# A change to a kernel

A Trainium2 kernel in raw Bass. Each change is traced through the code before it is run; then its result is given, and at the end why.

## The inputs

The reference program's inputs, by name, type and shape:

~~~text
x: float32 [128, 128, 128]
adj: float32 [128, 128]
L0_gnn_edge_bias: float32 [128, 128]
L0_gnn_gate_weight: float32 [128, 1]
L0_gnn_bias_gate: float32 [128, 1]
L0_gnn_out_edge_bias: float32 [128, 128]
L0_gnn_out_gate_weight: float32 [128, 1]
L0_gnn_out_bias_gate: float32 [128, 1]
L0_gnn_loop_gate: float32 [128, 1]
L0_ffn_Wg: float32 [128, 8]
L0_ffn_bg: float32 [8]
L0_ffn_W1: float32 [8, 128, 512]
L0_ffn_b1: float32 [8, 512]
L0_ffn_W2: float32 [8, 512, 128]
L0_ffn_b2: float32 [8, 128]
~~~

## The kernel

This version passes the check below. Parts that the changes do not touch are left out, as marked.

~~~python
from contextlib import ExitStack
import concourse.bass as bass
from concourse import mybir
F32 = mybir.dt.float32
F32R = mybir.dt.float32r
BF16 = mybir.dt.bfloat16
I32 = mybir.dt.int32
U32 = mybir.dt.uint32
ALU = mybir.AluOpType
ACT = mybir.ActivationFunctionType
AX_X = mybir.AxisListType.X
P = 128
G = 8
E = 8
EPS = 1e-5
RSQRT_SEED = float(0x5F3759DF)
TILE = 256
BLK = TILE // P
ROW = 2 * P + 4
W_AT, NEXT_AT, TOKEN_AT = 2 * P, 2 * P + 2, 2 * P + 3
PASSES = 2
NREG = PASSES * E
BIG = float(1 << 23)
class Turn:
    def __init__(self, group, step, unroll, total):
        self.group, self.step, self.unroll, self.total = group, step, unroll, total
        self.index = group * unroll + step
    def back(self, n):
        return Turn(self.group, self.step - n, self.unroll, self.total)
    def on(self, n):
        return Turn(self.group, self.step + n, self.unroll, self.total)
    def slot(self, ring):
        assert self.unroll % ring == 0
        return self.step % ring
    @property
    def real(self):
        return not isinstance(self.index, int) or 0 <= self.index < self.total
def wait_turn(eng, sem, each, turn, more):
    value = turn.group * (each * turn.unroll) + (each * turn.step + more)
    if not isinstance(value, int) or value > 0:
        eng.wait_ge(sem, value)
def wait_slot(eng, sems, each, turn, more):
    ring = len(sems)
    s = turn.slot(ring)
    wait_turn(eng, sems[s], each, Turn(turn.group, (turn.step - s) // ring, turn.unroll // ring, 0), more)
def turns(eng, unroll, total, body, spans):
    k = 0
    for first, last in spans:
        while k < first * unroll:
            body(Turn(k // unroll, k % unroll, unroll, total))
            k += 1
        with eng.Fori(first, last) as g:
            for s in range(unroll):
                body(Turn(g, s, unroll, total))
        k = last * unroll
    return k
def wait_apart(eng, holds, sem, each, turn, more):
    value = turn.group * (each * turn.unroll) + (each * turn.step + more)
    if isinstance(value, int):
        eng.wait_ge(sem, value)
    else:
        eng.to_reg(value)
        eng.wait_ge(holds, 1)
        eng.wait_ge(sem, value)
class Own:
    def __init__(self, eng, sem):
        self.eng, self.sem, self.n = eng, sem, 0
    def __call__(self, ins):
        ins.then_inc(self.sem, 1)
        self.n += 1
        return self.n
    def sync(self, until=None):
        until = self.n if until is None else until
        if until > 0:
            self.eng.wait_ge(self.sem, until)
def program(nc, x, adj, edge_bias, gate_weight, bias_gate, out_edge_bias, out_gate_weight,
            out_bias_gate, loop_gate, Wg, bg, W1, b1, W2, b2, out):
    NB, N, D = x.shape
    H = W1.shape[2]
    assert N == P and D == P and NB % (4 * G) == 0 and W1.shape[0] == E
    FC = H // P
    CHUNKS = NB // G
    TOKENS = NB * N
    NU = TOKENS // TILE + E - 2
    UNITS = PASSES * NU
    HIGH = (E - 2) * TOKENS
    NROWS = 2 * (E - 1) * TOKENS + TILE
    UA, UT = 4, 16
    WR, BR, GR, AHEAD = 2, 8, 16, 4
    EARLY = 2 * AHEAD
    PART = CHUNKS - 4
    RING = 5
    assert CHUNKS % UA == 0 and E == 8 and NU <= P and 16 * NROWS < 1 << 24
    LAG = 6
    TURNS = CHUNKS + LAG
    CUT = NU // UT
    UNIT_SPANS = [(1, CUT), (CUT + 1, UNITS // UT)]
    LOAD_SPANS = [(1, CUT), (CUT + 1, UNITS // UT)]
    def unit_at(k):
        return Turn(k // UT, k % UT, UT, UNITS)
    w_dram = nc.dram_tensor("w_split", (E, 2, P, 2 * H), F32).ap()
    b_dram = nc.dram_tensor("biases", (E, P, FC + 1), F32).ap()
    rows = nc.dram_tensor("rows", (NROWS, ROW), F32).ap()
    x_by_node = x.rearrange("b n d -> n b d")
    out_rows = out.rearrange("b n d -> (b n) d")
    with ExitStack() as ctx:
        def sb(name, shape, dt=F32):
            return ctx.enter_context(nc.sbuf_tensor(name, list(shape), dt))
        def sem(name):
            return ctx.enter_context(nc.semaphore(name))
        bank = ctx.enter_context(nc.psum_tensor("bank", [P, 8, 512], F32))
        ident = sb("ident", [P, P])
        ident_r = sb("ident_r", [P, P], F32R)
        before = sb("before", [P, P], BF16)
# ... lines 115 to 129 left out
        adj_in = sb("adj_in", [P, P])
        adj_out = sb("adj_out", [P, P])
        eb = sb("eb", [P, 2, P])
        eb_hi = sb("eb_hi", [P, 2, 4, P], F32R)
        eb_lo = sb("eb_lo", [P, 2, 4, P], F32R)
        gate_w = sb("gate_w", [P, 3])
        gate_b = sb("gate_b", [P, 2])
        wg_s = sb("wg_s", [P, E])
        bg_s = sb("bg_s", [P, E])
        xs = sb("xs", [P, 4, G, D])
        hs = sb("hs", [P, 2, G, D])
        row = sb("row", [P, RING, G, ROW])
        row_i = row[:].bitcast(I32)
        hT = sb("hT", [P, G, P])
        h2T = sb("h2T", [P, G, P])
# ... lines 145 to 152 left out
        logit = sb("logit", [P, G, E])
        top = sb("top", [P, G, 8])
        top_at = sb("top_at", [P, G, 8], U32)
        rt = sb("rt", [P, 3, G])
        pair = sb("pair", [P, PASSES, G])
        margin = sb("margin", [P, G])
        hot = sb("hot", [P, NREG, G + 1], BF16)
        count = sb("count", [P, NREG, G + 1], BF16)
        ranked = sb("ranked", [P, NREG, G])
        slot_low = sb("slot_low", [P, RING, G], I32)
        cls = sb("cls", [P, 6, PASSES, E])
        cls_i = sb("cls_i", [P, 2, PASSES, E], I32)
        begun = sb("begun", [P, 3, PASSES, E])
# ... lines 166 to 204 left out
        w_hi = [w_up[:, k] for k in range(E // 2)] + [held[:, k] for held in (w1_t, w2_t) for k in range(WR)]
        zero = ends_rep[:].rearrange("p i k t -> p (i k t)")[:, 0:ROW]
        ps_t = bank[:, 0:2, :].rearrange("p k (g m) -> p k g m", g=4)
        ps_in = bank[:, 2:4, :].rearrange("p k (g m) -> p k g m", g=4)
        ps_out = bank[:, 4:6, :].rearrange("p k (g m) -> p k g m", g=4)
        ps_gate = bank[:, 6, 0:4 * G].rearrange("p (g k) -> p g k", k=4)
        ps_logit = bank[:, 6, 64:64 + G * E].rearrange("p (g e) -> p g e", e=E)
        ps_rank = bank[:, 7, 64:64 + NREG * G].rearrange("p (c g) -> p c g", g=G)
        ps_tot = bank[:, 7, 0:NREG].rearrange("p (k e) -> p k e", e=E)
        ps_part = bank[:, 7, NREG:2 * NREG].rearrange("p (k e) -> p k e", e=E)
        ps_table = bank[0:32, 5, 0:P]
        ps_ends = bank[:, 4, :].rearrange("p (i k t) -> p i k t", i=2, k=PASSES)
        ps_h = [bank[:, 2 * s:2 * s + 2, :].rearrange("p k (c m) -> p (k c) m", m=TILE) for s in range(2)]
# ... lines 218 to 222 left out
        s_small = sem("small_inputs_loaded")
# ... lines 224 to 228 left out
        s_adj = sem("adj_matrices_ready")
        s_x = [sem(f"x_loaded{i}") for i in range(4)]
        s_norms = sem("norms_ready")
        s_h = sem("h_ready")
        s_ht_ps = sem("hT_in_psum")
        s_ht = sem("hT_copied")
        s_gate = sem("gates_in_psum")
        s_prod = sem("products_in_psum")
        s_sig = sem("sigmoids_ready")
# ... lines 238 to 242 left out
        s_h2t = sem("h2T_copied")
        s_logit = sem("logits_in_psum")
        s_lsum = sem("logits_read")
        s_margin = sem("margins_ready")
        s_rw = sem("row_weights_ready")
        s_hot = sem("counts_of_chunk_ready")
        s_rank = sem("ranks_in_psum")
        s_slot = sem("rows_placed")
        s_row = [sem(f"row_scattered{i}") for i in range(4)]
        s_late = [sem(f"late_row_scattered{i}") for i in range(CHUNKS - PART)]
        s_land = sem("late_chunks_landed")
        s_dve = sem("dve_own")
        s_pool = sem("pool_own")
        s_tot = sem("totals_in_psum")
# ... lines 257 to 285 left out
        N_CONST = 18
        block = ctx.enter_context(nc.Block())
        @block.sync
        def _(sp):
            def load_x(t):
                if t.real:
                    wait_turn(sp, s_x1, 1, t.back(4), 1)
                    b = t.index * G
                    sp.dma_start(xs[:, t.slot(4)], x_by_node[:, bass.ds(b, G), :]).then_inc(s_x[t.slot(4)], 16)
            def load_w(k):
                layer, e = k // (E // 2), 2 * (k % (E // 2))
                if layer == 0:
                    sp.dma_start(w_raw[k], W1[e:e + 2].rearrange("e p h -> p e h")).then_inc(s_wl[k], 16)
                else:
                    for i in range(2):
                        sp.dma_start(w_raw[k][:, i].rearrange("p (c d) -> p c d", c=FC),
                                     W2[e + i].rearrange("(c p) d -> p c d", p=P)).then_inc(s_wl[k], 16)
            def split_at(k):
                layer, e = k // (E // 2), 2 * (k % (E // 2))
                return w_dram[e:e + 2, layer].rearrange("e p h -> p e h")
            def store_hi(k):
                sp.wait_ge(s_whi, k + 1)
                sp.dma_start(split_at(k)[:, :, 0:H], w_hi[k].bitcast(F32)).then_inc(s_ws, 16)
            def store_lo(k):
                sp.wait_ge(s_wlo, k + 1)
                sp.dma_start(split_at(k)[:, :, H:2 * H], w_raw[k]).then_inc(s_wlo_out if k < 4 else s_ws, 16)
            def chunk_of(k):
                return Turn(k // UA, k % UA, UA, CHUNKS)
            def clear(first, until):
                for c in range(first, until):
                    sp.dma_start(rows[c * TOKENS:c * TOKENS + TILE].rearrange("(p j) k -> p j k", j=BLK),
                                 zero.unsqueeze(1).to_broadcast([P, BLK, ROW])).then_inc(s_blank, 16)
            def biases(first, until):
                with nc.allow_non_contiguous_dma(reason="biases, once"):
                    for e in range(first, until):
                        sp.dma_start(b_dram[e, :, 0:FC], b1[e].rearrange("(c p) -> p c", p=P)).then_inc(s_bias, 16)
# ... lines 322 to 356 left out
            for k in range(WR):
                for layer, dst in enumerate((w1_t, w2_t)):
                    sp.dma_start(dst[:, k].bitcast(F32).rearrange("p k h -> p (k h)"), w_dram[0, layer]).then_inc(s_pre, 16)
            sp.wait_ge(s_blank, 16 * 2 * (E - 1))
            sp.wait_ge(s_pre, 16 * 2 * WR)
            sp.wait_ge(s_tab, 1)
            MOST = 16 * (NROWS - 2 * TILE) + 2 * E - 1
            def entries(column, first, n, most, least=0):
                _, values = nc.values_load_multi_w_load_instructions(
                    table[column:column + 1, bass.ds(first, n)], engines=[mybir.EngineType.SP], min_val=least, max_val=most,
                    skip_runtime_bounds_check_because="VectorE makes the table's entries from counts that lie in these bounds")
                return values
            def codes(first, n):
                k = int(not isinstance(first, int) or first >= NU)
                return entries(k, first - k * NU, n, MOST)
            def rows_in(t, both):
                if t.real:
                    at = sp.snap(both >> 4, min_val=0, max_val=NROWS - TILE)
                    g = t.slot(GR)
                    wait_slot(sp, s_out, 16 * BLK, t, 0)
                    sp.dma_start(got[:, g].rearrange("p j k -> p (j k)"),
                                 rows[bass.ds(at, TILE)].rearrange("(p j) k -> p (j k)", j=BLK)).then_inc(s_got[g], 16)
# ... lines 379 to 394 left out
            def biases_in(t, code_):
                if t.real:
                    new = sp.snap(code_ & 7, min_val=0, max_val=E - 1)
                    k = t.slot(BR)
                    wait_turn(sp, s_y, 1, t, 1 - BR)
                    sp.dma_start(b_t[:, k], b_dram[bass.ds(new, 1)].rearrange("a p k -> (a p) k")).then_inc(s_bt[k], 16)
            def step(t, now, then, rows_too=True):
                if then is not None:
                    layer_in(t.on(1), then, 0)
                    biases_in(t.on(1), then)
                layer_in(t, now, 1)
                if rows_too:
                    rows_in(t.on(AHEAD), now)
# ... lines 408 to 412 left out
                def ready(k):
                    if k == AHEAD:
                        sp.wait_ge(s_land, 2)
                    sp.wait_ge(s_land, least[k] & 7)
# ... lines 417 to 445 left out
            def group(g, k):
                now = entries(k, g * UT - k * NU, UT + 1, MOST)
                for i in range(UT):
                    step(Turn(g, i, UT, UNITS), now[i], now[i + 1])
            def written_out(first, until):
                n = min(until + 1, (first // NU + 1) * NU) - first
                now = codes(first, n)
                for k in range(first, until):
                    i = k - first
                    step(unit_at(k), now[i], now[i + 1] if i + 1 < n else None, rows_too=k + AHEAD < NU or k >= NU)
# ... lines 456 to 493 left out
            def scatter_rows(t):
                if t.real:
                    wait_turn(pool, s_slot, 1, t, 1)
                    wait_turn(pool, s_rw, 1, t, 1)
                    r = t.index % RING
                    landing = s_row[t.index % 4] if t.index < PART else s_late[t.index - PART]
                    for b in range(G):
                        pool.indirect_dma_start(out=rows, out_offset=bass.IndirectOffsetOnAxis(ap=slot_low[:, r, b:b + 1], axis=0),
                                                in_=row[:, r, b, :], in_offset=None, bounds_check=NROWS - 1,
                                                oob_is_err=False).then_inc(landing, 16)
            def split_lo(k):
                pool.wait_ge(s_whi, k + 1)
                for e in range(2):
                    last = pool.tensor_tensor(w_raw[k][:, e].bitcast(F32R), w_raw[k][:, e], w_hi[k][:, e].bitcast(F32), ALU.subtract)
                last.then_inc(s_wlo, 1)
# ... lines 509 to 518 left out
            def landed(t):
                g = t.slot(GR)
                wait_apart(pool, s_const, s_out[g], 16 * BLK,
                           Turn(t.group, (t.step - g) // GR, t.unroll // GR, UNITS // GR), 16 * BLK)
                pool.sem_inc(s_landed, 1)
# ... lines 524 to 548 left out
        def _(act):
# ... lines 550 to 557 left out
            def split_hi(k):
                act.wait_ge(s_wl[k], 16 if k < E // 2 else 32)
                for e in range(2):
                    last = act.activation(w_hi[k][:, e], w_raw[k][:, e], ACT.Copy)
                last.then_inc(s_whi, 1)
            def gates(t):
                if t.real:
                    if isinstance(t.index, int) and t.index == 0:
                        act.wait_ge(s_small, 16 * 9)
                    wait_turn(act, s_gate, 1, t, 1)
                    wait_turn(act, s_tout, 2, t, -2)
                    for k in range(3):
                        bias = gate_b[:, k:k + 1] if k < 2 else 0.0
                        last = act.activation(sig[:, t.slot(2), k, :], ps_gate[:, :, k], ACT.Sigmoid, bias=bias)
                    last.then_inc(s_sig, 1)
            def times_in(t, halves):
                if t.real:
                    wait_turn(act, s_sig, 1, t, 1)
                    for k in halves:
                        wait_turn(act, s_prod, 2, t, k + 1)
                        wait_turn(act, s_tout, 2, t, k - 1)
                        for b in range(4 * k, 4 * k + 4):
                            last = act.activation(t_in[:, b, :], ps_in[:, k, b % 4, :], ACT.Copy, scale=sig[:, t.slot(2), 0, b:b + 1])
                        last.then_inc(s_tin, 1)
            def norm1(t, turn_):
                if t.real:
                    wait_turn(act, s_norms, 1, turn_, 0)
                    wait_turn(act, s_prod, 2, t, -2)
                    wait_turn(act, s_tout, 2, t, -2)
                    for b in range(G):
                        last = act.activation(hs[:, t.slot(2), b, :], xs[:, t.slot(4), b, :], ACT.Identity,
                                              scale=rstd[:, 0, b:b + 1], bias=shift[:, 0, b:b + 1])
                        if b % 4 == 3:
                            last.then_inc(s_h, 1)
            def norm2(t, turn_):
                if t.real:
                    wait_turn(act, s_norms, 1, turn_, 0)
                    for b in range(G):
                        last = act.activation(row[:, t.index % RING, b, 0:P], row[:, t.index % RING, b, P:2 * P], ACT.Identity,
                                              scale=rstd[:, 1, b:b + 1], bias=shift[:, 1, b:b + 1])
                        if b % 4 == 3:
                            last.then_inc(s_h2, 1)
            def copy_t(t, s_from, s_done_, dst, s_free):
                if t.real:
                    wait_turn(act, s_free, 1, t, 0)
                    for k in range(2):
                        wait_turn(act, s_from, 2, t, k + 1)
                        act.activation(dst[:, 4 * k:4 * k + 4, :], ps_t[:, k], ACT.Copy).then_inc(s_done_, 1)
            def row_weights(t):
                if t.real:
                    wait_turn(act, s_margin, 1, t, 1)
                    act.activation(row[:, t.index % RING, :, W_AT], margin[:], ACT.Sigmoid)
                    act.activation(row[:, t.index % RING, :, W_AT + 1], margin[:], ACT.Sigmoid, scale=-1.0).then_inc(s_rw, 1)
            def turn(t):
                norm1(t.back(1), t)
                norm2(t.back(4), t)
                times_in(t.back(2), [0])
                copy_t(t.back(1), s_ht_ps, s_ht, hT, s_gate)
                times_in(t.back(2), [1])
                row_weights(t.back(5))
                gates(t.back(1))
                copy_t(t.back(4), s_h2t_ps, s_h2t, h2T, s_logit)
                if isinstance(t.index, int) and 1 <= t.index <= 4:
                    for k in range(2 * t.index - 2, 2 * t.index):
                        split_hi(k)
            act.wait_ge(s_const, N_CONST)
            act.activation(warm[:], start_f[:], ACT.Sigmoid)
            act.activation(ident_r[:], ident[:], ACT.Copy).then_inc(s_adj, 1)
            for k in range(TURNS):
                turn(Turn(k // UA, k % UA, UA, CHUNKS))
            act.activation(warm[:], start_f[:], ACT.Gelu)
            def tile_hi(t):
                if t.real:
                    wait_turn(act, s_xt, 1, t, 1)
                    act.activation(in_hi[:, t.slot(2)], ps_x, ACT.Copy).then_inc(s_inhi, 1)
            def gelu(t):
                s, w = t.slot(2), t.slot(BR)
                wait_turn(act, s_hlo, 1, t, -1)
                wait_slot(act, s_bt, 16, t, 16)
                for c in range(FC):
                    if c % 2 == 0:
                        wait_turn(act, s_mm1, 2, t, c // 2 + 1)
                    last = act.activation(act_f[:, s, c, :], ps_h[s][:, c, :], ACT.Gelu, bias=b_t[:, w, c:c + 1])
                last.then_inc(s_act, 1)
            def copy_y(t):
                if t.real:
                    s, w = t.slot(2), t.slot(BR)
                    wait_turn(act, s_mm2, 1, t, 1)
                    wait_turn(act, s_o, 1, t, -1)
                    act.activation(y_t[:, s, :], ps_y[s], ACT.Identity, bias=b_t[:, w, FC:FC + 1]).then_inc(s_y, 1)
            def step(t):
                gelu(t)
                tile_hi(t.on(2))
                copy_y(t.back(1))
# ... lines 652 to 658 left out
        def _(dve):
# ... lines 660 to 666 left out
            def matrices():
# ... lines 668 to 677 left out
                own.sync()
                dve.tensor_copy(adj_in[:], tmp_m[:, 0, :]).then_inc(s_adj, 1)
                dve.tensor_copy(adj_out[:], tmp_m[:, 1, :]).then_inc(s_adj, 1)
                dve.wait_ge(s_small, 16 * 9)
                for k in range(2):
                    src = eb[:, k, :].unsqueeze(1).to_broadcast([P, 4, P])
                    own(dve.tensor_copy(eb_hi[:, k], src))
                    own.sync()
                    dve.tensor_tensor(eb_lo[:, k], src, eb_hi[:, k].bitcast(F32), ALU.subtract).then_inc(s_adj, 1)
            def place_ranks(t):
                if t.real:
                    wait_turn(dve, s_rank, 1, t, 1)
                    return own(dve.tensor_tensor(ranked[:], ps_rank, hot[:, :, 1:G + 1], ALU.mult))
            def place_rows(t, ranks):
                if t.real:
                    dve.tensor_copy(row_i[:, t.index % RING, :, TOKEN_AT], token_of[:, bass.ds(t.index * G, G)])
                    by_pass = ranked[:].rearrange("p (k e) g -> p k g e", e=E)
                    own.sync(ranks)
                    with nc.allow_low_precision(reason="whole numbers, one of them not zero"):
                        dve.tensor_reduce(slot_low[:, t.index % RING, :], by_pass[:, 0], AX_X, ALU.add)
                        dve.tensor_reduce(row_i[:, t.index % RING, :, NEXT_AT], by_pass[:, 1], AX_X, ALU.add).then_inc(s_slot, 1)
            def turn(t, before_):
                one, mid, two, rt_, pl = t, t.back(2), t.back(3), t.back(5), t.back(LAG)
                norms = one.real or two.real
                own.sync(before_)
                if t.index < CHUNKS + 4:
                    wait_turn(dve, s_norms, 1, t, 0)
                def sums(kind, src, b):
                    return dve.bn_stats(stats[:, kind, b:b + 2, :].rearrange("p g k -> p (g k)"),
                                        src[:, b:b + 2].rearrange("p g d -> p d g"))
                ranks = place_ranks(pl)
                if one.real:
                    wait_slot(dve, s_x, 16, one, 16)
                    for b in range(0, G // 2, 2):
                        sums(0, xs[:, one.slot(4)], b)
                place_rows(pl, ranks)
                if two.real:
                    if two.index == 3:
                        dve.wait_ge(s_wlo_out, 16 * 4)
                    left = two.index - RING
                    if left >= 0:
                        dve.wait_ge(s_row[left % 4], 16 * G * (left // 4 + 1))
                    wait_turn(dve, s_tout, 2, two, 2)
                    dve.scalar_tensor_tensor(out=row[:, two.index % RING, :, P:2 * P], in0=t_sum[:], scalar=0.0,
                                             in1=xs[:, two.slot(4)], op0=ALU.max, op1=ALU.add).then_inc(s_x1, 1)
                summed = 0
                if one.real:
# ... lines 725 to 728 left out
                if two.real:
                    wait_turn(dve, s_x1, 1, two, 1)
                    for b in range(0, G, 2):
                        last = sums(1, row[:, two.index % RING, :, P:2 * P], b)
                    summed = own(last)
                if rt_.real:
                    wait_turn(dve, s_logit, 1, rt_, 1)
                    dve.tensor_tensor(logit[:], ps_logit, bg_s[:].unsqueeze(1).to_broadcast([P, G, E]), ALU.add).then_inc(s_lsum, 1)
                def times_out(b):
                    if mid.real:
                        if b % 4 == 0:
                            wait_turn(dve, s_prod, 2, mid, b // 4 + 1)
                            wait_turn(dve, s_tin, 2, mid, b // 4 + 1)
                        if two.real and b == 0:
                            wait_turn(dve, s_x1, 1, two, 1)
                        ins = dve.scalar_tensor_tensor(out=t_sum[:, b, :], in0=ps_out[:, b // 4, b % 4, :],
                                                       scalar=sig[:, mid.slot(2), 1, b:b + 1], in1=t_in[:, b, :],
                                                       op0=ALU.mult, op1=ALU.add)
                        if b % 4 == 3:
                            return own(ins)
                def add_loop(b, done):
                    if mid.real:
                        if b % 4 == 0:
                            own.sync(done)
                        ins = dve.scalar_tensor_tensor(out=t_sum[:, b, :], in0=hs[:, mid.slot(2), b, :],
                                                       scalar=sig[:, mid.slot(2), 2, b:b + 1], in1=t_sum[:, b, :],
                                                       op0=ALU.mult, op1=ALU.add)
                        if b % 4 == 3:
                            ins.then_inc(s_tout, 1)
                def find(b):
                    if rt_.real:
                        return dve.max_index(top_at[:, b, :], top[:, b, :], logit[:, b, :])
# ... lines 761 to 769 left out
                if rt_.real:
                    wait_turn(dve, s_lsum, 1, rt_, 1)
                    for b in range(G):
                        last = dve.max(top[:, b, :], logit[:, b, :])
# ... lines 774 to 806 left out
                if norms:
                    own.sync(at)
                    at = own(dve.scalar_tensor_tensor(out=y, in0=c, scalar=5.0, in1=now, op0=ALU.add, op1=ALU.mult))
                if rt_.real:
                    own.sync(paired)
                    signed = own(dve.tensor_scalar(sign, order, 2.0, -1.0, ALU.mult, ALU.add))
                    wait_turn(dve, s_rank, 1, rt_, 0)
                    dve.tensor_copy(hot[:, :, 0:1], count[:, :, G:G + 1])
                if norms:
                    own.sync(at)
                    at = own(dve.tensor_tensor(a, y, y, ALU.mult))
                if rt_.real:
                    hotted = own(dve.tensor_tensor(hot[:, :, 1:G + 1].rearrange("p (k e) g -> p k e g", e=E),
                                                   iota_f[:].unsqueeze(1).unsqueeze(3).to_broadcast([P, PASSES, E, G]),
                                                   pair[:].unsqueeze(2).to_broadcast([P, PASSES, E, G]), ALU.is_equal))
                times_out(2)
                if norms:
                    own.sync(at)
                    at = own(dve.scalar_tensor_tensor(out=c, in0=a, scalar=-0.5 * 0.375 ** 3, in1=var, op0=ALU.mult, op1=ALU.mult))
                if rt_.real:
                    wait_turn(dve, s_rw, 1, rt_, 0)
                    own.sync(signed)
                    dve.tensor_tensor(margin[:], diff, sign, ALU.mult).then_inc(s_margin, 1)
                first = times_out(3)
                if norms:
                    own.sync(at)
                    if one.real:
                        wait_turn(dve, s_h, 2, one, 0)
                    else:
                        dve.wait_ge(s_h, 2 * CHUNKS)
                    wait_turn(dve, s_h2, 2, two, 0)
                    at = own(dve.scalar_tensor_tensor(out=rstd[:], in0=c, scalar=1.5 * 0.375, in1=y, op0=ALU.add, op1=ALU.mult))
                if rt_.real:
                    if rt_.index == PART:
                        dve.tensor_copy(part[:], count[:, :, G]).then_inc(s_part, 1)
                        dve.wait_ge(s_part, 1)
                    own.sync(hotted)
                    dve.tensor_tensor_scan(count[:].rearrange("p c g -> p (c g)"), keep[:].rearrange("p c g -> p (c g)"),
                                           hot[:].rearrange("p c g -> p (c g)"), 0.0, ALU.mult, ALU.add).then_inc(s_hot, 1)
                add_loop(0, first)
                add_loop(1, first)
                if norms:
                    own.sync(at)
                    dve.scalar_tensor_tensor(out=shift[:], in0=mean, scalar=-1.0, in1=rstd[:],
                                             op0=ALU.mult, op1=ALU.mult).then_inc(s_norms, 1)
# ... lines 852 to 931 left out
            dve.tensor_scalar(code[:, 2 * PASSES + 1:2 * PASSES + 2], of_unit[:, 1:2], float(CHUNKS - PART), 1.0,
                              ALU.mult, ALU.add).then_inc(s_code, 1)
            for i in range(2):
                dve.tensor_copy(ends_rep[:, i], ends[:, i].unsqueeze(2).to_broadcast([P, PASSES, P])).then_inc(s_ends, 1)
            dve.wait_ge(s_tab_ps, 1)
            dve.tensor_copy(table[:], ps_table).then_inc(s_tab, 1)
            final = Turn((CHUNKS - 1) // UA, (CHUNKS - 1) % UA, UA, CHUNKS)
            ranks = place_ranks(final)
            place_rows(final, ranks)
            dve.wait_ge(s_ends_ps, 1)
            skips = skip[:].rearrange("p (k t) j -> p j k t", k=PASSES)
            for j in range(BLK):
                own(dve.tensor_scalar(skips[:, j], ps_ends[:, 1, :, 0:NU], slot_f[:, j:j + 1], None, ALU.is_le))
            own.sync()
            for j in range(BLK):
                own(dve.scalar_tensor_tensor(out=skips[:, j], in0=ps_ends[:, 0, :, 0:NU], scalar=slot_f[:, j:j + 1],
                                             in1=skips[:, j], op0=ALU.is_gt, op1=ALU.max))
            own.sync()
            def tile_lo(t):
                if t.real:
                    wait_turn(dve, s_inhi, 1, t, 1)
                    k = t.slot(2)
                    dve.tensor_tensor(in_lo[:, k], ps_x, in_hi[:, k].bitcast(F32), ALU.subtract).then_inc(s_inlo, 1)
            def hidden_hi(t):
                s = t.slot(2)
                wait_turn(dve, s_mm2, 1, t, -1)
                wait_turn(dve, s_act, 1, t, 1)
                dve.tensor_copy(act_hi[:, s], act_f[:, s]).then_inc(s_hhi, 1)
            def hidden_lo(t):
                s = t.slot(2)
                wait_turn(dve, s_hhi, 1, t, 1)
                dve.tensor_tensor(act_lo[:, s], act_f[:, s], act_hi[:, s].bitcast(F32), ALU.subtract).then_inc(s_hlo, 1)
            def sum_up(t, second):
                if t.real:
                    g = t.slot(GR)
                    wait_turn(dve, s_o, 1, t, 1)
                    at = TOKEN_AT if second else NEXT_AT
                    dve.scalar_tensor_tensor(out=to_row[:, g, :], in0=skip[:, bass.ds(t.index, 1), :].rearrange("p a j -> p (a j)"),
                                             scalar=BIG, in1=got_i[:, g, :, at], op0=ALU.mult, op1=ALU.max)
                    for j in range(BLK):
                        w = got[:, g, j, W_AT + second:W_AT + second + 1]
                        last = dve.scalar_tensor_tensor(out=got[:, g, j, P:2 * P], in0=ps_o[:, j, :], scalar=w,
                                                        in1=got[:, g, j, P:2 * P], op0=ALU.mult, op1=ALU.add)
                    last.then_inc(s_done, 1)
            def step(t, second):
                sum_up(t.back(2), second)
                hidden_hi(t)
                tile_lo(t.on(2))
                hidden_lo(t)
# ... lines 981 to 993 left out
        def _(pe):
# ... lines 995 to 997 left out
            pe.wait_ge(s_adjc, 1)
            def transposed(t, src, s_src, s_dst, bank_free, more):
                for b in range(G):
                    if b % 4 == 0:
                        wait_turn(pe, s_src, 2, t, 1 + b // 4)
                        wait_turn(pe, *bank_free, more + b // 4)
                    last = pe.transpose(ps_t[:, b // 4, b % 4, :], src(b), ident[:])
                    if b % 4 == 3:
                        last.then_inc(s_dst, 1)
            def products(t, halves):
                if t.real:
                    wait_turn(pe, s_h, 2, t, 2)
                    if isinstance(t.index, int) and t.index == 0:
                        pe.wait_ge(s_adj, 5)
                    for k in halves:
                        rhs = hs[:, t.slot(2), 4 * k:4 * k + 4, :]
                        wait_turn(pe, s_tin, 2, t, k - 1)
                        wait_turn(pe, s_tout, 2, t, k - 1)
                        for dst, w, e in ((ps_in, adj_in, 0), (ps_out, adj_out, 1)):
                            pe.matmul(dst[:, k], w[:], rhs, start=True, stop=False)
                            pe.matmul(dst[:, k], ident_r[:], eb_hi[:, e], start=False, stop=False)
                            last = pe.matmul(dst[:, k], ident_r[:], eb_lo[:, e], start=False, stop=True)
                        last.then_inc(s_prod, 1)
            def ranks(t):
                if t.real:
                    wait_turn(pe, s_slot, 1, t, 0)
                    wait_turn(pe, s_hot, 1, t, 1)
                    pe.matmul(ps_rank, before[:], hot[:, :, 1:G + 1], start=True, stop=False)
                    pe.matmul(ps_rank, ones_b[:], region[:], start=False, stop=False)
                    pe.matmul(ps_rank, ones_b[:], count[:, :, 0:G], start=False, stop=True).then_inc(s_rank, 1)
            def small(t, s_src, src, w, dst, s_free, s_dst, more=0):
                if t.real:
                    if isinstance(t.index, int) and t.index == 0:
                        pe.wait_ge(s_small, 16 * 9)
                    wait_turn(pe, s_free, 1, t, more)
                    for b in range(G):
                        if b % 4 == 0:
                            wait_turn(pe, s_src, 2, t, 1 + b // 4)
                        last = pe.matmul(dst(b), src[:, b, :], w[:], start=True, stop=True)
                    last.then_inc(s_dst, 1)
            def turn(t):
                one, two = t.back(1), t.back(4)
                products(t.back(2), [0])
                h2t_before = (s_h2t, 2, two)
                if one.real:
                    transposed(one, lambda b: hs[:, one.slot(2), b, :], s_h, s_ht_ps, h2t_before, -1)
                products(t.back(2), [1])
                if one.real:
                    wait_turn(pe, s_lsum, 1, two, 0)
                small(one, s_ht, hT, gate_w, lambda b: ps_gate[:, b, 0:3], s_sig, s_gate)
                if two.real:
                    transposed(two, lambda b: row[:, two.index % RING, b, 0:P], s_h2, s_h2t_ps,
                               *(((s_ht, 2, one), 1) if one.real else (h2t_before, -1)))
                ranks(t.back(5))
                if two.real:
                    pe.wait_ge(s_sig, min(t.index, CHUNKS))
                small(two, s_h2t, h2T, wg_s, lambda b: ps_logit[:, b, :], s_lsum, s_logit)
            for k in range(TURNS):
                turn(Turn(k // UA, k % UA, UA, CHUNKS))
            pe.wait_ge(s_lsum, CHUNKS)
            pe.matmul(ps_tot.rearrange("p k e -> p (k e)"), ones_b[:], count[:, :, G], start=True, stop=True)
            pe.wait_ge(s_part, 1)
            pe.matmul(ps_part.rearrange("p k e -> p (k e)"), ones_b[:], part[:], start=True, stop=True).then_inc(s_tot, 1)
            pe.wait_ge(s_code, 4)
            pe.wait_ge(s_tout, 2 * CHUNKS)
            pe.transpose(ps_table, code[:], ident[:]).then_inc(s_tab_ps, 1)
            pe.wait_ge(s_ends, 2)
            for i in range(2):
                for k in range(PASSES):
                    last = pe.matmul(ps_ends[:, i, k], ends_rep[:, i, k], ident[:], start=True, stop=True)
            last.then_inc(s_ends_ps, 1)
            def unit_turned(t):
                if t.real:
                    g = t.slot(GR)
                    wait_slot(pe, s_got, 16, t, 16)
                    wait_turn(pe, s_inlo, 1, t, 0)
                    for j in range(BLK):
                        last = pe.transpose(ps_x[:, j * P:(j + 1) * P], got[:, g, j, 0:P], ident[:])
                    last.then_inc(s_xt, 1)
            def layer1(t):
                s, w = t.slot(2), t.slot(WR)
                wait_slot(pe, s_w1, 16, t, 16)
                wait_turn(pe, s_inlo, 1, t, 1)
                wait_turn(pe, s_act, 1, t, -1)
                for c in range(FC):
                    hi, lo = (w1_t[:, w, k, c * P:(c + 1) * P] for k in range(2))
                    pe.matmul(ps_h[s][:, c, :], hi, in_hi[:, s], start=True, stop=False)
                    pe.matmul(ps_h[s][:, c, :], hi, in_lo[:, s], start=False, stop=False)
                    last = pe.matmul(ps_h[s][:, c, :], lo, in_hi[:, s], start=False, stop=True)
                    if c % 2:
                        last.then_inc(s_mm1, 1)
            def layer2(t):
                if t.real:
                    s, w = t.slot(2), t.slot(WR)
                    wait_slot(pe, s_w2, 16, t, 16)
                    wait_turn(pe, s_hhi, 1, t, 1)
                    wait_turn(pe, s_y, 1, t, -1)
                    for c in range(FC):
                        hi, lo = (w2_t[:, w, k, c * P:(c + 1) * P] for k in range(2))
                        pe.matmul(ps_y[s], hi, act_hi[:, s, c, :], start=(c == 0), stop=False)
                        pe.matmul(ps_y[s], lo, act_hi[:, s, c, :], start=False, stop=False)
                    wait_turn(pe, s_hlo, 1, t, 1)
                    for c in range(FC):
                        hi = w2_t[:, w, 0, c * P:(c + 1) * P]
                        last = pe.matmul(ps_y[s], hi, act_lo[:, s, c, :], start=False, stop=(c == FC - 1))
                    last.then_inc(s_mm2, 1)
            def unit_back(t):
                if t.real:
                    wait_turn(pe, s_y, 1, t, 1)
                    wait_turn(pe, s_done, 1, t, 0)
                    s = t.slot(2)
                    for j in range(BLK):
                        last = pe.transpose(ps_o[:, j, :], y_t[:, s, j * P:(j + 1) * P], ident[:])
                    last.then_inc(s_o, 1)
            def step(t):
                layer1(t)
                unit_back(t.back(2))
                unit_turned(t.on(2))
                layer2(t.back(1))
            for k in range(2):
                unit_turned(unit_at(k))
            pe.wait_ge(s_slot, CHUNKS)
            k = turns(pe, UT, UNITS, step, UNIT_SPANS)
            for k in range(k, UNITS):
                step(unit_at(k))
            last = unit_at(UNITS - 1)
            unit_back(last.back(1))
            layer2(last)
            unit_back(last)
_INS = ["x", "adj", "L0_gnn_edge_bias", "L0_gnn_gate_weight", "L0_gnn_bias_gate", "L0_gnn_out_edge_bias",
        "L0_gnn_out_gate_weight", "L0_gnn_out_bias_gate", "L0_gnn_loop_gate", "L0_ffn_Wg", "L0_ffn_bg",
        "L0_ffn_W1", "L0_ffn_b1", "L0_ffn_W2", "L0_ffn_b2"]
def kernel(**inputs):
# ... lines 1131 to 1136 left out
    for name in _INS:
        a = _np.ascontiguousarray(inputs[name])
        arrays[f"in_{name}_dram"] = a
        args.append(nc.dram_tensor(f"in_{name}_dram", a.shape, _mybir.dt.from_np(a.dtype), kind="ExternalInput").ap())
    shape = inputs["x"].shape
    args.append(nc.dram_tensor("out_0_dram", shape, _mybir.dt.float32, kind="ExternalOutput").ap())
# ... lines 1143 to 1146 left out
~~~

## The check

Each version is built for the chip and then run in the instruction-level simulator with its race detector on. The run must end, and the outputs must be finite and agree with the reference within bounds. A version can fail by a data race, a semaphore race, a deadlock, NaN or inf, wrong values, a read of memory that it has not written, or a refusal by the build. The simulator fills memory that was never written with NaN and refuses most reads of bytes that still belong to an earlier tile.

## Change 1, to the kernel above

~~~diff
--- before.py
+++ after.py
@@ -156,7 +156,7 @@
         rt = sb("rt", [P, 3, G])
         pair = sb("pair", [P, PASSES, G])
         margin = sb("margin", [P, G])
-        hot = sb("hot", [P, NREG, G + 1], BF16)
+        hot = sb("hot", [P, 2, NREG, G + 1], BF16)
         count = sb("count", [P, NREG, G + 1], BF16)
         ranked = sb("ranked", [P, NREG, G])
         slot_low = sb("slot_low", [P, RING, G], I32)
@@ -208,7 +208,7 @@
         ps_in = bank[:, 2:4, :].rearrange("p k (g m) -> p k g m", g=4)
         ps_out = bank[:, 4:6, :].rearrange("p k (g m) -> p k g m", g=4)
         ps_gate = bank[:, 6, 0:4 * G].rearrange("p (g k) -> p g k", k=4)
-        ps_logit = bank[:, 6, 64:64 + G * E].rearrange("p (g e) -> p g e", e=E)
+        ps_logit = bank[:, 7, 256:256 + G * E].rearrange("p (g e) -> p g e", e=E)
         ps_rank = bank[:, 7, 64:64 + NREG * G].rearrange("p (c g) -> p c g", g=G)
         ps_tot = bank[:, 7, 0:NREG].rearrange("p (k e) -> p k e", e=E)
         ps_part = bank[:, 7, NREG:2 * NREG].rearrange("p (k e) -> p k e", e=E)
@@ -247,6 +247,7 @@
         s_rw = sem("row_weights_ready")
         s_hot = sem("counts_of_chunk_ready")
         s_rank = sem("ranks_in_psum")
+        s_rread = sem("ranks_read")
         s_slot = sem("rows_placed")
         s_row = [sem(f"row_scattered{i}") for i in range(4)]
         s_late = [sem(f"late_row_scattered{i}") for i in range(CHUNKS - PART)]
@@ -687,12 +688,12 @@
             def place_ranks(t):
                 if t.real:
                     wait_turn(dve, s_rank, 1, t, 1)
-                    return own(dve.tensor_tensor(ranked[:], ps_rank, hot[:, :, 1:G + 1], ALU.mult))
-            def place_rows(t, ranks):
+                    dve.tensor_tensor(ranked[:], ps_rank, hot[:, t.slot(2), :, 1:G + 1], ALU.mult).then_inc(s_rread, 1)
+            def place_rows(t):
                 if t.real:
                     dve.tensor_copy(row_i[:, t.index % RING, :, TOKEN_AT], token_of[:, bass.ds(t.index * G, G)])
                     by_pass = ranked[:].rearrange("p (k e) g -> p k g e", e=E)
-                    own.sync(ranks)
+                    wait_turn(dve, s_rread, 1, t, 1)
                     with nc.allow_low_precision(reason="whole numbers, one of them not zero"):
                         dve.tensor_reduce(slot_low[:, t.index % RING, :], by_pass[:, 0], AX_X, ALU.add)
                         dve.tensor_reduce(row_i[:, t.index % RING, :, NEXT_AT], by_pass[:, 1], AX_X, ALU.add).then_inc(s_slot, 1)
@@ -705,12 +706,14 @@
                 def sums(kind, src, b):
                     return dve.bn_stats(stats[:, kind, b:b + 2, :].rearrange("p g k -> p (g k)"),
                                         src[:, b:b + 2].rearrange("p g d -> p d g"))
-                ranks = place_ranks(pl)
+                if pl.index < CHUNKS - 2:
+                    place_ranks(pl)
                 if one.real:
                     wait_slot(dve, s_x, 16, one, 16)
                     for b in range(0, G // 2, 2):
                         sums(0, xs[:, one.slot(4)], b)
-                place_rows(pl, ranks)
+                if pl.index < CHUNKS - 2:
+                    place_rows(pl)
                 if two.real:
                     if two.index == 3:
                         dve.wait_ge(s_wlo_out, 16 * 4)
@@ -733,6 +736,8 @@
                     summed = own(last)
                 if rt_.real:
                     wait_turn(dve, s_logit, 1, rt_, 1)
+                    if rt_.index == CHUNKS - 1:
+                        dve.wait_ge(s_rank, CHUNKS - 1)
                     dve.tensor_tensor(logit[:], ps_logit, bg_s[:].unsqueeze(1).to_broadcast([P, G, E]), ALU.add).then_inc(s_lsum, 1)
                 def times_out(b):
                     if mid.real:
@@ -810,13 +815,12 @@
                 if rt_.real:
                     own.sync(paired)
                     signed = own(dve.tensor_scalar(sign, order, 2.0, -1.0, ALU.mult, ALU.add))
-                    wait_turn(dve, s_rank, 1, rt_, 0)
-                    dve.tensor_copy(hot[:, :, 0:1], count[:, :, G:G + 1])
+                    dve.tensor_copy(hot[:, rt_.slot(2), :, 0:1], count[:, :, G:G + 1])
                 if norms:
                     own.sync(at)
                     at = own(dve.tensor_tensor(a, y, y, ALU.mult))
                 if rt_.real:
-                    hotted = own(dve.tensor_tensor(hot[:, :, 1:G + 1].rearrange("p (k e) g -> p k e g", e=E),
+                    hotted = own(dve.tensor_tensor(hot[:, rt_.slot(2), :, 1:G + 1].rearrange("p (k e) g -> p k e g", e=E),
                                                    iota_f[:].unsqueeze(1).unsqueeze(3).to_broadcast([P, PASSES, E, G]),
                                                    pair[:].unsqueeze(2).to_broadcast([P, PASSES, E, G]), ALU.is_equal))
                 times_out(2)
@@ -841,8 +845,9 @@
                         dve.tensor_copy(part[:], count[:, :, G]).then_inc(s_part, 1)
                         dve.wait_ge(s_part, 1)
                     own.sync(hotted)
+                    wait_turn(dve, s_rank, 1, rt_, 0)
                     dve.tensor_tensor_scan(count[:].rearrange("p c g -> p (c g)"), keep[:].rearrange("p c g -> p (c g)"),
-                                           hot[:].rearrange("p c g -> p (c g)"), 0.0, ALU.mult, ALU.add).then_inc(s_hot, 1)
+                                           hot[:, rt_.slot(2)].rearrange("p c g -> p (c g)"), 0.0, ALU.mult, ALU.add).then_inc(s_hot, 1)
                 add_loop(0, first)
                 add_loop(1, first)
                 if norms:
@@ -935,9 +940,9 @@
                 dve.tensor_copy(ends_rep[:, i], ends[:, i].unsqueeze(2).to_broadcast([P, PASSES, P])).then_inc(s_ends, 1)
             dve.wait_ge(s_tab_ps, 1)
             dve.tensor_copy(table[:], ps_table).then_inc(s_tab, 1)
-            final = Turn((CHUNKS - 1) // UA, (CHUNKS - 1) % UA, UA, CHUNKS)
-            ranks = place_ranks(final)
-            place_rows(final, ranks)
+            last = [Turn(k // UA, k % UA, UA, CHUNKS) for k in (CHUNKS - 2, CHUNKS - 1)]
+            place_ranks(last[0])
+            place_rows(last[0])
             dve.wait_ge(s_ends_ps, 1)
             skips = skip[:].rearrange("p (k t) j -> p j k t", k=PASSES)
             for j in range(BLK):
@@ -946,6 +951,8 @@
             for j in range(BLK):
                 own(dve.scalar_tensor_tensor(out=skips[:, j], in0=ps_ends[:, 0, :, 0:NU], scalar=slot_f[:, j:j + 1],
                                              in1=skips[:, j], op0=ALU.is_gt, op1=ALU.max))
+            place_ranks(last[1])
+            place_rows(last[1])
             own.sync()
             def tile_lo(t):
                 if t.real:
@@ -1004,57 +1011,76 @@
                     last = pe.transpose(ps_t[:, b // 4, b % 4, :], src(b), ident[:])
                     if b % 4 == 3:
                         last.then_inc(s_dst, 1)
-            def products(t, halves):
-                if t.real:
-                    wait_turn(pe, s_h, 2, t, 2)
-                    if isinstance(t.index, int) and t.index == 0:
-                        pe.wait_ge(s_adj, 5)
-                    for k in halves:
-                        rhs = hs[:, t.slot(2), 4 * k:4 * k + 4, :]
+            def product(t, k, out):
+                if t.real:
+                    dst, w = (ps_out, adj_out) if out else (ps_in, adj_in)
+                    if not out:
+                        wait_turn(pe, s_h, 2, t, 2)
+                        if t.index == 0:
+                            pe.wait_ge(s_adj, 5)
                         wait_turn(pe, s_tin, 2, t, k - 1)
                         wait_turn(pe, s_tout, 2, t, k - 1)
-                        for dst, w, e in ((ps_in, adj_in, 0), (ps_out, adj_out, 1)):
-                            pe.matmul(dst[:, k], w[:], rhs, start=True, stop=False)
-                            pe.matmul(dst[:, k], ident_r[:], eb_hi[:, e], start=False, stop=False)
-                            last = pe.matmul(dst[:, k], ident_r[:], eb_lo[:, e], start=False, stop=True)
+                    pe.matmul(dst[:, k], w[:], hs[:, t.slot(2), 4 * k:4 * k + 4, :], start=True, stop=False)
+                    pe.matmul(dst[:, k], ident_r[:], eb_hi[:, out], start=False, stop=False)
+                    last = pe.matmul(dst[:, k], ident_r[:], eb_lo[:, out], start=False, stop=True)
+                    if out:
                         last.then_inc(s_prod, 1)
             def ranks(t):
                 if t.real:
-                    wait_turn(pe, s_slot, 1, t, 0)
+                    wait_turn(pe, s_rread, 1, t, 0)
                     wait_turn(pe, s_hot, 1, t, 1)
-                    pe.matmul(ps_rank, before[:], hot[:, :, 1:G + 1], start=True, stop=False)
+                    pe.matmul(ps_rank, before[:], hot[:, t.slot(2), :, 1:G + 1], start=True, stop=False)
                     pe.matmul(ps_rank, ones_b[:], region[:], start=False, stop=False)
                     pe.matmul(ps_rank, ones_b[:], count[:, :, 0:G], start=False, stop=True).then_inc(s_rank, 1)
-            def small(t, s_src, src, w, dst, s_free, s_dst, more=0):
-                if t.real:
-                    if isinstance(t.index, int) and t.index == 0:
-                        pe.wait_ge(s_small, 16 * 9)
-                    wait_turn(pe, s_free, 1, t, more)
-                    for b in range(G):
-                        if b % 4 == 0:
-                            wait_turn(pe, s_src, 2, t, 1 + b // 4)
-                        last = pe.matmul(dst(b), src[:, b, :], w[:], start=True, stop=True)
-                    last.then_inc(s_dst, 1)
+            def gates(t, k):
+                if t.real:
+                    if k == 0:
+                        if t.index == 0:
+                            pe.wait_ge(s_small, 16 * 9)
+                        wait_turn(pe, s_sig, 1, t, 0)
+                    wait_turn(pe, s_ht, 2, t, 1 + k)
+                    for b in range(4 * k, 4 * k + 4):
+                        last = pe.matmul(ps_gate[:, b, 0:3], hT[:, b, :], gate_w[:], start=True, stop=True)
+                    if k:
+                        last.then_inc(s_gate, 1)
+            def logits(t, k):
+                if t.real:
+                    if k == 0:
+                        wait_turn(pe, s_lsum, 1, t, 0)
+                        wait_turn(pe, s_rread, 1, t.back(t.index - ranked_by(t)), 0)
+                    wait_turn(pe, s_h2t, 2, t, 1 + k)
+                    for b in range(4 * k, 4 * k + 4):
+                        last = pe.matmul(ps_logit[:, b, :], h2T[:, b, :], wg_s[:], start=True, stop=True)
+                    if k:
+                        last.then_inc(s_logit, 1)
+            LATE = CHUNKS - 2
+            def ranked_by(t):
+                return t.index if t.index < LATE else t.index - 1
             def turn(t):
-                one, two = t.back(1), t.back(4)
-                products(t.back(2), [0])
+                one, mid, two, three = t.back(1), t.back(2), t.back(4), t.back(5)
+                early = three if three.index < LATE else t.back(TURNS)
                 h2t_before = (s_h2t, 2, two)
+                product(mid, 0, 0)
+                logits(early, 0)
+                product(mid, 0, 1)
+                logits(early, 1)
                 if one.real:
                     transposed(one, lambda b: hs[:, one.slot(2), b, :], s_h, s_ht_ps, h2t_before, -1)
-                products(t.back(2), [1])
-                if one.real:
-                    wait_turn(pe, s_lsum, 1, two, 0)
-                small(one, s_ht, hT, gate_w, lambda b: ps_gate[:, b, 0:3], s_sig, s_gate)
+                product(mid, 1, 0)
+                gates(one, 0)
+                product(mid, 1, 1)
+                gates(one, 1)
                 if two.real:
                     transposed(two, lambda b: row[:, two.index % RING, b, 0:P], s_h2, s_h2t_ps,
                                *(((s_ht, 2, one), 1) if one.real else (h2t_before, -1)))
-                ranks(t.back(5))
-                if two.real:
-                    pe.wait_ge(s_sig, min(t.index, CHUNKS))
-                small(two, s_h2t, h2T, wg_s, lambda b: ps_logit[:, b, :], s_lsum, s_logit)
-            for k in range(TURNS):
+                    if two.index >= LATE:
+                        for k in range(2):
+                            logits(two, k)
+                if three.index < CHUNKS - 1:
+                    ranks(three)
+            for k in range(TURNS - 1):
                 turn(Turn(k // UA, k % UA, UA, CHUNKS))
-            pe.wait_ge(s_lsum, CHUNKS)
+            pe.wait_ge(s_hot, CHUNKS)
             pe.matmul(ps_tot.rearrange("p k e -> p (k e)"), ones_b[:], count[:, :, G], start=True, stop=True)
             pe.wait_ge(s_part, 1)
             pe.matmul(ps_part.rearrange("p k e -> p (k e)"), ones_b[:], part[:], start=True, stop=True).then_inc(s_tot, 1)
@@ -1066,6 +1092,7 @@
                 for k in range(PASSES):
                     last = pe.matmul(ps_ends[:, i, k], ends_rep[:, i, k], ident[:], start=True, stop=True)
             last.then_inc(s_ends_ps, 1)
+            ranks(Turn((CHUNKS - 1) // UA, (CHUNKS - 1) % UA, UA, CHUNKS))
             def unit_turned(t):
                 if t.real:
                     g = t.slot(GR)
@@ -1116,7 +1143,7 @@
                 layer2(t.back(1))
             for k in range(2):
                 unit_turned(unit_at(k))
-            pe.wait_ge(s_slot, CHUNKS)
+            pe.wait_ge(s_rread, CHUNKS)
             k = turns(pe, UT, UNITS, step, UNIT_SPANS)
             for k in range(k, UNITS):
                 step(unit_at(k))
~~~

### Trace

1. The diff, hunk by hunk.
- `hot` becomes [P, 2, NREG, G+1], two slots.
- `ps_logit` moves from bank 6 to bank 7, columns 256–319. `ps_rank` holds 64–191 there, `ps_tot` 0–15, `ps_part` 16–31.
- New semaphore `s_rread`.
- `place_ranks` increments `s_rread`, no longer `own`; `place_rows` waits on it.
- DVE `turn`: placing is skipped for chunks CHUNKS-2 and CHUNKS-1; `s_rank` wait added before the last logit read; the `s_rank` wait moves from the `hot` copy to the scan.
- DVE tail: both chunks are placed there, the last after `skips`.
- PE: products, gates and logits split in halves; logits shift to turn c+5 except the last two; `s_sig` and `s_lsum` waits dropped; loop one turn shorter; last `ranks` after `ps_ends`; final wait is on `s_rread`.

2. Bank 7 in a middle turn T, chunk c = T-5. PE issues `logits(early, ...)` for c. Could it write while DVE still reads `ps_rank`? The wait is `s_rread` at `t.back(t.index - ranked_by(t))`, with `ranked_by` = c, so value c: ranks of chunks 0..c-1 read. DVE's `place_ranks(pl)` in turn T is chunk T-6 = c-1, and it increments on completion. The `s_lsum` >= c wait covers the earlier logit read. No overlap.

3. The opposite direction: `ranks(c)` at the end of turn T against DVE's read of `ps_logit`. `ranks` waits `s_hot` >= c+1. The scan that raises it follows the logit add on DVE, which also waits `s_lsum` for that chunk. Next, DVE reads ranks c after `s_rank` >= c+1, and PE's next bank-7 write is logits c+1, needing `s_rread` >= c+1. The ring closes. The PSUM page's collision rule is per bank and quadrant, so disjoint columns would not have helped; the semaphores do.

4. The late chunks, LATE = CHUNKS-2. PE turn LATE+4: logits(LATE-1) at the start, then logits(LATE) after waits `s_lsum` >= LATE and `s_rread` >= LATE-1, then ranks(LATE-1) under `s_hot` >= LATE. Can DVE read logit LATE while ranks(LATE-1) is written? DVE turn LATE+5 begins with `place_ranks(LATE-1)`, since LATE-1 < CHUNKS-2, and that waits `s_rank` >= LATE first. Closed.

PE turn LATE+5: logits(LATE+1) waits `s_rread` >= LATE and `s_lsum` >= LATE+1, then ranks(LATE). DVE turn LATE+6 places nothing, but before reading the logits of CHUNKS-1 it runs `dve.wait_ge(s_rank, CHUNKS - 1)`, so ranks(LATE) is complete. That line is exactly the one needed.

`early` for later turns is `t.back(TURNS)`, a negative index, not real. In turn LATE+6, `two` = CHUNKS is not real and `three.index` = CHUNKS-1 fails `< CHUNKS - 1`. The dropped turn CHUNKS+5 had no real product, transpose or logits.

5. The tail in bank 7. PE waits `s_hot` >= CHUNKS, so the last logit read is done, then writes `ps_tot` and `ps_part` with start=True while ranks of CHUNKS-2 are unread. As the Trainium skill's PSUM page states, such a start clears written-bits, not data; nothing adds to those ranks later. DVE reads them in `place_ranks(last[0])`, with `s_rank` already at CHUNKS-1. PE's `ranks` of CHUNKS-1 waits `s_rread` >= CHUNKS-1, so after that read. `ps_tot` is consumed before `s_code`, judging by the wait of 4; the DVE lines between are left out.

6. Is there a cycle in the tail? DVE: table copy, `place_ranks(last[0])` (s_rread = CHUNKS-1), wait `s_ends_ps`, skips, `place_ranks(last[1])` waiting `s_rank` >= CHUNKS. PE: table transpose, `ps_ends`, ranks(CHUNKS-1), unit 0. PE reaches the ranks without waiting on anything DVE does after them. Unit 0 may wait for rows whose scatter needs `s_slot` = CHUNKS, which DVE raises without unit 0. No cycle.

7. `hot` slots. `t.slot(2)` uses UA = 4, so slot is chunk parity, negative steps included. Chunk c overwrites the slot of c-2, read by the ranks matmul of c-2. In turn T, `place_ranks(c-1)` has waited `s_rank` >= c. For c = CHUNKS-1 the added wait of CHUNKS-1 does it. Chunk CHUNKS-2 then sits in the other slot until its late read.

8. The copy `hot[..., 0:1]` from `count` lost its `s_rank` wait. Does it read the previous scan stale? The VectorE page says the drain does not make same-engine read-after-write safe. But the `s_rank` >= c wait at the turn's start implies `s_hot` >= c, hence scan c-1 complete; for CHUNKS-1 the new wait supplies it. The scan overwrites `count` only after `s_rank` >= c, so the matmul of c-1 has read it. The order holds with another line carrying it.

9. `own` bookkeeping. `place_ranks` returns nothing now and neither caller uses a value. `place_rows` waits `s_rread` >= index+1 before reducing `ranked`. `ranked` is overwritten by `last[1]` after the reductions of `last[0]`, with the first skips and their `own.sync()` between. The scatters wait `s_slot`, still raised in chunk order 0..CHUNKS-1. Row slots: five live chunks CHUNKS-5..CHUNKS-1, and the latest reuse waits on chunk CHUNKS-6, below LATE.

10. PE halves. `product(..., 0)` carries the `s_h`, `s_tin`, `s_tout` waits before the out product of the same half, which follows in queue order; `s_prod` rises only after out. Gates half 0 waits `s_sig` >= c and `s_ht` >= 2c+1; half 1 2c+2; ACT reads bank 6 only after `s_gate`. The dropped `s_lsum` and `s_sig` waits guarded the shared bank 6, which in the chunk turns now holds gates alone. Is the last sigmoid finished before later use of bank 6? `pe.wait_ge(s_tout, 2 * CHUNKS)` follows `s_tin`, which follows `s_sig`.

11. Deadlock through ACT: `copy_t(t.back(4), ..., s_logit)` in turn T needs logits of T-5, issued at PE's start of turn T, which needs h2T copied in ACT's turn T-1 and `s_rread` from the start of DVE's turn T. For LATE+1 the copy needs `s_logit` >= LATE+1, given at the end of PE turn LATE+4. `gates(one, 0)` needs ACT's `copy_t(one)`, which precedes `times_in(..., [1])` and so does not need the second product. Each leg points backward.

12. Final wait `s_rread` >= CHUNKS in place of `s_slot`: it covers the bank-7 read and, following the skips, the `ps_ends` read. The lines naming the banks of `ps_x`, `ps_y` and `ps_o` are left out, as are part of the DVE tail and the DVE loop bounds. `ps_x` is written before that wait, as it was against the earlier version's `s_slot`. Operands keep their engines; `hot` grows by 288 bytes per partition.

13. Weighing: no fault met. The riskiest new access is DVE's logit read of chunk CHUNKS-1 in bank 7 beside ranks(CHUNKS-2), closed by `dve.wait_ge(s_rank, CHUNKS - 1)`. The remaining doubt is the unseen bank of `ps_x`. The forecast is a pass.

Verdict before the run: it passes the check (chance of passing: 86 in 100).

### Result

The version passed the check. It also gave the right result on a Trainium2 chip.

## Why change 1 passed

A near version failed with a data race:

~~~text
RaceCondition: Single-core race (core 0)
WRITE(count) without proper synchronization with prior op READ(count) which is PE instruction #751, but this WRITE is only synchronized with PE instructions through #750.
Prior Instruction I-11607 :  PE Matmult wait:S[logits_read]>=16 out=[dt.float32@bank_set+3584:[[4096, 128], [1, 16]]] in=[dt.bfloat16@count_set+8:[[144, 128], [9, 16]], dt.bfloat16@ones_b_set:[[128, 128], [1, 128]]] start_tensor_calc=True stop_tensor_calc=True tile_size=(128, 128) tile_position=(0, 0) 
[cut]
~~~

From that version to this one:

~~~diff
--- before.py
+++ after.py
@@ -1081,5 +1081,5 @@
             for k in range(TURNS - 1):
                 turn(Turn(k // UA, k % UA, UA, CHUNKS))
-            pe.wait_ge(s_lsum, CHUNKS)
+            pe.wait_ge(s_hot, CHUNKS)
             pe.matmul(ps_tot.rearrange("p k e -> p (k e)"), ones_b[:], count[:, :, G], start=True, stop=True)
             pe.wait_ge(s_part, 1)
~~~

The most fragile place is the totals matmul on `count[:, :, G]`. The change defers `ranks` of chunk CHUNKS-1 until after `ps_ends`. In the earlier kernel that call ran inside the loop and made the PE queue wait on `s_hot` for the last chunk, so a later `pe.wait_ge(s_lsum, CHUNKS)` was enough. With that protection gone, `pe.wait_ge(s_hot, CHUNKS)` puts the read after the last `tensor_tensor_scan`.

The near version kept the `s_lsum` wait, which DVE meets at the logit add, well before the scan. The message names that read: `logits_read` at 16, input `count_set+8` with step 9 and count 16 (column G of each register), output at 3584 = 7 x 512, the start of bank 7, which is `ps_tot`. The unordered write is likely the last scan. Its moved wait, `wait_turn(dve, s_rank, 1, rt_, 0)`, covers only `ranks` through CHUNKS-2, likely ending at #750, and not #751. Totals without the last chunk would then be possible.

The rule comes from the message and the code: the write must be ordered with the read of the same buffer.

The trace in hindsight. The forecast was right. The deciding line was quoted in step 5, but only for bank 7: "so the last logit read is done". That is true, yet `pe.wait_ge(s_lsum, CHUNKS)` would have given the same. The `count` read by the `ps_tot` matmul was not traced. Step 8 considered only the readers in `ranks` before the scan overwrites `count`, so the order the near version lost was not closed. Recounts agree: columns 256–319 and 64–191, 288 bytes, and the turn LATE+4 to LATE+6 waits. Steps 5 and 12 rested partly on left-out lines, the consumption of `ps_tot` and the bank of `ps_x`. The pass settles both for the simulator, and the chip's right result fits.

To carry over. When a change defers a call that waits on a semaphore, list the later readers on that queue that relied on its wait, and check that each buffer they read, here `count`, is still ordered with its last writer.
